# A change to a kernel

A Trainium2 kernel in raw Bass. Each change is traced through the code before it is run; then its result is given, and at the end why.

## The inputs

From the reference program:

~~~python
kernel_name = 'mk_gnn_preln_d2_gnn_r32_e39a25'
~~~

The reference program's inputs, by name, type and shape:

~~~text
x: float32 [3125, 128]
src: int32 [103125]
dst: int32 [103125]
edge_attr_64: float32 [103125, 64]
L0_gnn_W1: float32 [128, 256]
L0_gnn_a_src1: float32 [256]
L0_gnn_a_dst1: float32 [256]
L0_gnn_b1: float32 [256]
L0_gnn_W2: float32 [256, 128]
L0_gnn_a_src2: float32 [128]
L0_gnn_a_dst2: float32 [128]
L0_gnn_b2: float32 [128]
L1_gnn_W: float32 [128, 128]
L1_gnn_att_src: float32 [128]
L1_gnn_att_dst: float32 [128]
L1_gnn_bias: float32 [128]
L1_gnn_We: float32 [64, 128]
L1_gnn_be: float32 [128]
~~~

## The kernel

This version passes the check below. Parts that the changes do not touch are left out, as marked.

~~~python
from collections import namedtuple
from contextlib import ExitStack
import concourse.bass as bass
from concourse import mybir
def gat_stack_kernel(nc, x, edges, W1, a_src1, a_dst1, b1, W2, a_src2, a_dst2, b2,
                     W3, a_src3, a_dst3, b3, out):
    fp32, bf16 = mybir.dt.float32, mybir.dt.bfloat16
    i32, u8 = mybir.dt.int32, mybir.dt.uint8
    ALU, ACT, AX = mybir.AluOpType, mybir.ActivationFunctionType, mybir.AxisListType
    MAX_OVER_PARTITIONS = bass.bass_isa.ReduceOp.max
    N, D = x.shape
    E = edges.shape[0]
    H1 = W1.shape[1]
    KH = H1 // 128
    P = 125
    T = N // P
    WQ = 5
    NW = N // WQ
    WC = T * WQ
    WG = NW // P
    TW = P // WQ
    SLOTS = 256
    REAL = SLOTS - WQ
    KC = SLOTS // 128
    LANES = 4
    PAIR = LANES // KC
    EP = E // P
    SAMPLE = 33
    NS = EP // SAMPLE
    CAP = 254
    CT = 5
    NC = T // CT
    CD = CT * P
    CW = CD // WQ
    RING = 8
    LEAD = 5
    HW = D + 1
    AW = D + 2
    EX = EP + T
    U = 10
    EPS, SLOPE = 1e-5, 0.2
    SPAN_LIMIT = 100.0
    MAGIC = 12582912.0
    assert T * P == N and NW * WQ == N and WG * P == NW and EP * P == E and NS * SAMPLE == EP
    assert EX % U == 0 and WC == P
    WP = -(-P // PAIR) * PAIR
    SPLIT = (0, 26, 52, 78, 102, P)
    WMAX = 26
    COLS = 128
    OH = COLS * WMAX * KC
    x_v = x.rearrange("(t p) f -> p t f", p=P)
    out_v = out.rearrange("(t p) f -> p t f", p=P)
    rest_d = nc.dram_tensor("count_rest", (P, T, N), fp32).ap()
    g_d = nc.dram_tensor("g_lines", (3, T * P), fp32).ap()
    ext_d = nc.dram_tensor("ext_lines", (5, 2 * P), fp32).ap()
    ctx = ExitStack()
    with ctx:
        def sb(name, shape, dt=fp32):
            return ctx.enter_context(nc.sbuf_tensor(name, shape, dt))
        def sem(name):
            return ctx.enter_context(nc.semaphore(name))
        C = sb("C", [P, NW * WC], u8)
# ... lines 63 to 143 left out
        before = sc_b[0:P, 0:NS * NW].rearrange("p (k w) -> p k w", k=NS)
        NSL = WG * SLOTS
        def slot_plane(at):
            return scratch[0:P, at:at + NSL].rearrange("p (g e) -> p g e", g=WG)
# ... lines 148 to 180 left out
        ps = ctx.enter_context(nc.psum_tensor("ps", [128, 8 * 512], fp32))
        def tiles(at, n=CT, width=P, rows=P):
            return ps[0:rows, at:at + 128 * n].rearrange("p (t c) -> p t c", c=128)[:, :, 0:width]
        def acc_at(t):
            return 512 * (t // 3) + HW * (t % 3)
        ROWU, TOP1, TOP0, WORK, NEW = 1024, 1664, 2304, 3072, 3072
        ROWV = TOP1
        def work_at(i):
            return WORK + 128 * i
        def new_at(t):
            return NEW + 512 * (t // 3) + AW * (t % 3)
# ... lines 192 to 196 left out
        KEYS = (0, 1536)
        G0T = [3584 + 128 * t for t in range(4)] + [1920]
        HALF = [(0, 14, 0), (14, WMAX, 2048)]
# ... lines 200 to 293 left out
        rest_pe = sem("rest_pe")
        Steps = namedtuple("Steps", "top_done top_T top_max m_lin rows_ready pe_done raw_ready raw_used z_lin rz_ready "
                                    "x_ready ln_lin ln_stats ln_pool ln_ready g_ready feat_T feat_sb h1_ps h1_half "
                                    "h1_rest h1_sb new_ps new_sb res_lin")
        F = Steps(*(sem(name) for name in Steps._fields))
        K = Steps(*(sem("careful_" + name) for name in Steps._fields))
        N_WEIGHTS, N_CONSTS = 15, 7
        LAYERS = 3
        Q = LAYERS * NC
        AHEAD = 5
        PASS_AHEAD = 6
        FIRST = 4
        EARLY_TILES = 15
        LATE = 20
        FEAT_AT = (4, 4, 4, 4, 3)
        POOL_S = tuple(range(3, T, 2))
        NP = len(POOL_S)
        N_PROD = T - NP
        At = namedtuple("At", "tops chain kappa z stats pool pe act rest_pe rest_act")
        USUAL = (At(1, (3, 4, 5, 6), 6, (8, 9, 10), None, (14,), (12, 15, 21), (14, 17, 23), 18, 20),
                 At(1, (3, 4, 5, 6), 6, (8, 9, 10), (13, 14), (14, 19), (18, None, 21), (16, 20, 23), None, None),
                 At(1, (3, 4, 5, 6), 6, (8, 9, 10), None, (14, 17, 20), (None,) * 3, (None,) * 3, None, None))
        BEFORE_LAST = (At(1, (3, 4, 5, 6), 6, (8, 9, 10), None, (14,), (12, 14, 19), (13, 16, 21), 17, 18),
                       At(1, (3, 4, 5, 6), 6, (8, 9, 10), (13, 14), (14, 19), (17, None, 19), (16, 19, 21), None, None))
        TURN = (At(None, (1, 1, 2, 2), 3, (3, 3, 3), None, (11,), (7, 9, 13), (9, 12, 15), 11, 13),
                At(None, (1, 1, 2, 2), 3, (3, 3, 3), (8, 8), (11, 15), (14, None, 16), (13, 14, 17), None, None))
        EXPS = {(0, 0): 1, (1, 0): 2, (1, EARLY_TILES): 3, (1, LATE): 4, (2, 0): 5, (2, EARLY_TILES): 6, (2, LATE): 7}
        EXT_NO = (1, 2, 4)
        LINES = {(0, 0): 1, (1, 0): 2, (1, EARLY_TILES): 3, (2, 0): 4, (2, EARLY_TILES): 5}
        def turn(q):
            return q and q % NC == 0
        def post_at(q):
            L = (q - 1) // NC
            return TURN[L] if turn(q) else BEFORE_LAST[L] if q % NC == NC - 1 and L < 2 else USUAL[L]
        def in_odd(k):
            return k >= AHEAD and k % 2 == 1
        LAST_ODD = max(k for k in range(T) if in_odd(k))
        def top_at(q, k):
            if turn(q) and k >= LATE:
                return (21, 21, 22, 22, 23)[k - LATE]
            return (k - AHEAD) * (T - 3) // (T - 1 - AHEAD)
        def join_at(q):
            return top_at(q, T - 1) if turn(q) else top_at(q, T - 1) + 1
        def rows_at(q):
            return 23 if turn(q) else 22
        def pool_before(s):
            return sum(1 for i in POOL_S if i < s)
        def pool_no(q, s):
            return q * NP + pool_before(s)
        def prod_no(q, s):
            return q * N_PROD + s - pool_before(s)
        def pass_at(q, s):
            if turn(q) and s >= LATE:
                return q * T + 20 + (s - LATE) // 2
            return q * T + s - PASS_AHEAD
        def slot_free(n):
            s = n % T
            return n - RING if s < RING else n - (RING - 1) if s < T - 1 else n - (T - 1)
        block = ctx.enter_context(nc.Block())
        @block.sync
        def _(sp):
            sp.dma_start(edge_sb[:, :, :], edges.rearrange("(p k) c -> p k c", p=P)).then_inc(edges_in, 16)
            sp.dma_start(xr[:, :, :], x_v).then_inc(x_in, 16)
            sp.dma_start(w1[:, :], W1).then_inc(weights_in, 16)
            sp.dma_start(w2[:, :, 0:D], W2.rearrange("(k p) f -> p k f", p=128)).then_inc(weights_in, 16)
            sp.dma_start(w3[:, 0:D], W3).then_inc(weights_in, 16)
            for k in range(KH):
                sp.dma_start(b1c[:, k:k + 1], b1[128 * k:128 * (k + 1)].unsqueeze(1)).then_inc(weights_in, 16)
            for i, a in enumerate((a_src1, a_dst1)):
                for k in range(KH):
# ... lines 364 to 369 left out
            def store(c):
                sp.wait_ge(y_ready, c + 1)
                sp.dma_start(out_v[:, c * CT:(c + 1) * CT, :], xr[:, c * CT:(c + 1) * CT, :]).then_inc(out_done, 16)
            def write_lines(L, t0, t1):
                sp.wait_ge(g_done, LINES[L, t0])
                sp.dma_start(g_d[L, t0 * P:t1 * P].rearrange("(t p) -> p t", p=P), g_row[L % 2][:, t0:t1],
                             allow_slow_non_contiguous=True).then_inc(lines_stored, 16)
            def ga_load(q):
                L, c = q // NC, q % NC
                sp.wait_ge(lines_stored, 16 * LINES[L, 0 if L == 0 or c < EARLY_TILES // CT else EARLY_TILES])
                if q > 1:
                    sp.wait_ge(over_done, pool_no(q - 1, 0))
                    sp.wait_ge(ga_loaded, 16 * (q - 1))
                sp.dma_start(ga[q % 2], g_d[L, c * CD:(c + 1) * CD].unsqueeze(0).broadcast_to([P, CD])
                             ).then_inc(ga_loaded, 16)
            def exchange(e):
                sp.wait_ge(ext_ready, e + 1)
                sp.dma_start(ext_d[e, :].rearrange("(p i) -> p i", i=2), ext[:, :]).then_inc(ext_out, 16)
                sp.wait_ge(ext_out, 16 * (e + 1))
                sp.dma_start(ext_rows, ext_d[e, :].unsqueeze(0).broadcast_to([P, 2 * P])).then_inc(ext_in, 16)
# ... lines 390 to 392 left out
            for L in range(LAYERS):
# ... lines 394 to 401 left out
                if L < LAYERS - 1:
# ... lines 403 to 405 left out
                    ga_load((L + 1) * NC + 1)
                else:
                    for c in range(1, NC):
                        store(c)
# ... lines 410 to 438 left out
        def _(pool):
# ... lines 440 to 461 left out
            def norm_scalars(S, var, mean, r, nb, half, n):
                g.tensor_scalar(r, var, EPS, None, ALU.add).then_inc(S.ln_pool, 1)
                pool.wait_ge(S.ln_pool, n + 1)
                g.tensor_tensor(r, r, half, ALU.pow).then_inc(S.ln_pool, 1)
                g.tensor_scalar(nb, mean, -1.0, None, ALU.mult).then_inc(S.ln_pool, 1)
                pool.wait_ge(S.ln_pool, n + 3)
                g.tensor_tensor(nb, nb, r, ALU.mult).then_inc(S.ln_ready, 1)
            pool.wait_ge(F.ln_stats, 1)
            norm_scalars(F, mv[:, :, 1], mv[:, :, 0], rstd[:, :], nbias[:, :], neghalf[:, :], 0)
            def scalars(L):
# ... lines 472 to 479 left out
                pool.wait_ge(scal_lin, n + 1)
                g.tensor_scalar(margin, width, 0.5 if L else 0.0, None, ALU.mult).then_inc(scal_lin, 1)
                pool.wait_ge(scal_lin, n + 3)
                g.tensor_scalar(wide_ext[L % 2][:, :], extg[L % 2][:, :], margin, None, ALU.add).then_inc(scal_lin, 1)
# ... lines 484 to 487 left out
            def units(L, t0, t1):
                g.tensor_scalar(a_unit[L % 2][:, t0:t1], ab[L][:, t0:t1, 0], wide_ext[L % 2][:, 1:2], 1.0 / SPAN_LIMIT,
                                ALU.add, ALU.mult).then_inc(unit_ready, 1)
            def cuts(L, t0, t1):
                g.tensor_scalar(b_cut[L % 2][:, t0:t1], ab[L][:, t0:t1, 1], wide_ext[L % 2][:, 1:2], 1.0 - SLOPE,
                                ALU.min, ALU.mult).then_inc(cut_ready, 1)
            def backs(L, t0, t1, n):
                if t0 == 0:
                    pool.wait_ge(sig_ready, L + 1)
                    g.tensor_tensor(shift[L % 2][:, :], sigma[L % 2][:, :], tau[L % 2][:, :], ALU.add).then_inc(back_lin, 1)
                g.tensor_scalar(b_low[L % 2][:, t0:t1], ab[L][:, t0:t1, 1], wide_ext[L % 2][:, 1:2], None, ALU.subtract)
                pool.wait_ge(cut_ready, n + 1)
                g.tensor_tensor(b_rest[:, t0:t1], ab[L][:, t0:t1, 1], b_cut[L % 2][:, t0:t1],
                                ALU.subtract).then_inc(back_lin, 1)
                pool.wait_ge(back_lin, n + 1 + (L + 1))
                g.tensor_scalar(back_of[L % 2][:, t0:t1], b_rest[:, t0:t1], shift[L % 2][:, :], None,
                                ALU.subtract).then_inc(back_low, 1)
            def block_product(q, s):
                n, A = pool_no(q, s), slot[s]
                pool.wait_ge(rowmax_ok, n + 1)
                g.tensor_tensor(A, A, wide[n % 2], ALU.mult).then_inc(pool_done, 1)
            def scaled(S, q):
                pool.wait_ge(S.rz_ready, q + 1)
                pool.wait_ge(S.feat_T, min(q, NC))
                g.tensor_tensor(agg, raw[:, :, 0:D], rz[:, :].unsqueeze(2).broadcast_to([P, CT, D]),
                                ALU.mult).then_inc(S.raw_used, 1)
            def post(S, q, part, done):
                L, c = q // NC, q % NC
                xc = xr[:, c * CT:(c + 1) * CT, :]
                if L == 1 and part == 0:
                    scaled(S, q)
                    pool.wait_ge(S.raw_used, q + 1)
                    g.tensor_tensor(xc, xc, agg, ALU.add).then_inc(S.x_ready, 1)
                elif L == 1:
                    pool.wait_ge(S.ln_stats, c + 2)
                    pool.wait_ge(S.g_ready, c)
                    norm_scalars(S, mvc[:, :, 1], mvc[:, :, 0], rstd[:, 0:CT], nbias[:, 0:CT], neghalf[:, 0:CT], c * 3 + 3)
                elif part == 0:
                    scaled(S, q)
                elif part == 1:
                    pool.wait_ge(S.raw_used, q + 1)
                    g.tensor_tensor(xc, xc, agg, ALU.add).then_inc(S.res_lin, 1)
                else:
                    pool.wait_ge(S.res_lin, c + 1)
                    g.tensor_tensor(xc, xc, b3r[:, :].unsqueeze(1).broadcast_to([P, CT, D]),
                                    ALU.add).then_inc(done, 1)
            def scale_tiles(L, t0):
                t1 = t0 + CT
                pool.wait_ge(exps_ready, EXPS[L, 0 if t0 < EARLY_TILES else t0])
                pool.wait_ge(F.pe_done, (L * NC - 1) * T + t1)
                g.tensor_tensor(hB3[:, t0:t1, :], hA[:, t0:t1, :],
                                e_src[L % 2][:, t0:t1].unsqueeze(2).broadcast_to([P, CT, HW]),
                                ALU.mult).then_inc(y_scaled, 1)
            def last_bias():
                xc = xr[:, (NC - 1) * CT:T, :]
                pool.wait_ge(F.g_ready, NC)
                g.tensor_tensor(xc, xc, b3r[:, :].unsqueeze(1).broadcast_to([P, CT, D]), ALU.add).then_inc(b3_added, 1)
# ... lines 545 to 554 left out
            def chunk(q):
                L, c = q // NC, q % NC
                for s in range(T):
                    if q and s in post_at(q).pool:
                        post(F, q - 1, post_at(q).pool.index(s), y_ready)
                    if c == NC - 1 and L < LAYERS - 1:
                        if s == 11:
                            scalars(L + 1)
                            pool.wait_ge(scal_lin, 5 * (L + 2))
                            cuts(L + 1, 0, EARLY_TILES)
                            units(L + 1, 0, EARLY_TILES)
                            backs(L + 1, 0, EARLY_TILES, 2 * L + 1)
                        if s in (17, 21, 23):
                            scale_tiles(L + 1, (17, 21, 23).index(s) * CT)
                    if turn(q):
                        if s == 3:
                            pool.wait_ge(F.new_sb, q - 1)
                            units(L, EARLY_TILES, LATE)
                        if s == 5:
                            scale_tiles(L, EARLY_TILES)
                        if s == 21:
                            pool.wait_ge(F.new_sb, q)
                            cuts(L, EARLY_TILES, T)
                            units(L, LATE, T)
                            backs(L, EARLY_TILES, T, 2 * L)
                            scale_tiles(L, LATE)
                    if q == Q - 1 and s == 22:
                        last_bias()
                    if s in POOL_S:
                        block_product(q, s)
            for q in range(Q):
                chunk(q)
            def careful():
                pool.drain().then_inc(arrived, 1)
                pool.wait_ge(arrived, 5)
                pool.wait_ge(K.ln_stats, 1)
                norm_scalars(K, mv[:, :, 1], mv[:, :, 0], rstd[:, :], nbias[:, :], neghalf[:, :], 0)
                pool.wait_ge(careful_g0, 1)
                g.tensor_tensor(xr[:, :, :], xr[:, :, :], b2r[:, :].unsqueeze(1).broadcast_to([P, T, D]),
                                ALU.add).then_inc(careful_b2, 1)
                pool.wait_ge(careful_b2, 1)
                for L in range(LAYERS):
                    pool.wait_ge(careful_ext, L + 1)
                    g.partition_all_reduce(extg[0][:, :], ext[:, :], P, MAX_OVER_PARTITIONS).then_inc(careful_extg, 1)
# ... lines 599 to 605 left out
        def _(dve):
# ... lines 607 to 623 left out
            dve.wait_ge(start_lin, 1)
            v.tensor_scalar(start_i[:, :], start_f[:, :], 0.0, float(E - REAL), ALU.max,
                            ALU.min).then_inc(starts_ok, 1)
            v.memset(hA[:, :, D:HW], 1.0).then_inc(h_ones, 1)
# ... lines 628 to 654 left out
            def one_hots(t, part=None):
                c, i = t // CT, t % 2
                first, last_w = SPLIT[t % CT], SPLIT[t % CT + 1]
                w0, w1_ = 0, last_w - first
                if part is not None:
                    w0, w1_ = HALF[part][0], min(HALF[part][1], w1_)
                g0, g1 = w0 // PAIR, -(-w1_ // PAIR)
# ... lines 662 to 679 left out
            def extremes(L, t0, t1):
                a = ab[L][:, t0:t1, 0]
                v.tensor_scalar(a_neg[:, t0:t1], a, -1.0, None, ALU.mult).then_inc(ext_lin, 1)
                last = v.tensor_reduce(ext[:, 0:1], a, AX.X, ALU.max)
                return last
            def extremes_early(L):
                if L:
                    dve.wait_ge(F.new_sb, (L - 1) * NC + EARLY_TILES // CT)
                    dve.wait_ge(ext_out, 16 * (2 * L - 1))
                else:
                    dve.wait_ge(ab_ready, 1)
                t1 = EARLY_TILES if L else T
                extremes(L, 0, t1)
                dve.wait_ge(ext_lin, EXT_NO[L])
                v.tensor_reduce(ext[:, 1:2], a_neg[:, 0:t1], AX.X, ALU.max).then_inc(ext_ready, 1)
            def extremes_late(L):
                dve.wait_ge(F.new_sb, L * NC)
                dve.wait_ge(ext_out, 16 * 2 * L)
                extremes(L, EARLY_TILES, T)
                dve.wait_ge(ext_lin, EXT_NO[L] + 1)
                v.tensor_reduce(ext[:, 1:2], a_neg[:, EARLY_TILES:T], AX.X, ALU.max).then_inc(ext_ready, 1)
            def over_nodes(e, into, done):
                dve.wait_ge(ext_in, 16 * (e + 1))
                v.tensor_reduce(into[:, :], ext_rows.rearrange("p (n i) -> p i n", i=2), AX.X, ALU.max).then_inc(done, 1)
            def set_mode(L):
                width, ok = spread[L % 2][:, 0:1], within[:, 0:1]
# ... lines 706 to 719 left out
            def inverse_r(L, t0, t1):
                dve.wait_ge(exps_ready, EXPS[L, t0])
                v.reciprocal(r_inv[L % 2][:, t0:t1], r_src[L % 2][:, t0:t1]).then_inc(rinv_ready, 1)
# ... lines 723 to 728 left out
            def top_step(S, unit, q, s):
                counts = C5[:, q % NC, s, :]
                n = q * (T + 1)
                odd = in_odd(s)
                at_ = TOP1 if odd else TOP0
                top = ps[0:P, at_:at_ + CD]
                same = [k for k in range(s) if in_odd(k) == odd]
                if same:
                    dve.wait_ge(S.top_done, n + same[-1] + 1)
                elif q:
                    dve.wait_ge(S.top_done, n)
                if s == LAST_ODD and q:
                    dve.wait_ge(S.top_T, q)
                dest = top_a if s == LAST_ODD else top
                if same:
                    v.scalar_tensor_tensor(dest, counts, unit[:, s:s + 1], top, ALU.min, ALU.max).then_inc(S.top_done, 1)
                else:
                    v.tensor_scalar(dest, counts, unit[:, s:s + 1], None, ALU.min).then_inc(S.top_done, 1)
            def join_tops(S, q):
                dve.wait_ge(S.top_done, q * (T + 1) + T)
                v.tensor_tensor(top_a, top_a, ps[0:P, TOP0:TOP0 + CD], ALU.max).then_inc(S.top_done, 1)
            def maxima(S, q, part, scale, low):
                tc = slice(q % NC * CT, (q % NC + 1) * CT)
                if part == 0:
                    dve.wait_ge(S.top_T, q + 1)
                    v.tensor_reduce(mu[:, :], tiles(WORK), AX.X, ALU.max).then_inc(S.top_max, 1)
                elif part == 1:
                    dve.wait_ge(S.top_max, q + 1)
                    v.scalar_tensor_tensor(e_top[:, :], mu[:, :], scale, low[:, tc], ALU.mult, ALU.add).then_inc(S.m_lin, 1)
                elif part == 2:
                    dve.wait_ge(S.m_lin, 2 * q + 1)
                    v.scalar_tensor_tensor(m_top[:, :], e_top[:, :], SLOPE, e_top[:, :], ALU.mult,
                                           ALU.max).then_inc(S.m_lin, 1)
            def back_factor(q):
                L, c = q // NC, q % NC
                dve.wait_ge(F.m_lin, 2 * q + 2)
                dve.wait_ge(kappa_ready, q)
                v.scalar_tensor_tensor(back[:, :], m_top[:, :], -1.0, back_of[L % 2][:, c * CT:(c + 1) * CT], ALU.mult,
                                       ALU.add).then_inc(back_ready, 1)
            def fast_maxima(q, part):
                L, c = q // NC, q % NC
                if part == 1:
                    dve.wait_ge(back_low, LINES[L, 0 if L == 0 or c < EARLY_TILES // CT else EARLY_TILES])
                if part < 3:
                    maxima(F, q, part, SPAN_LIMIT, b_low[L % 2])
                else:
                    back_factor(q)
            def sums_inverse(S, q, part):
                z, r = zk[:, 1, :] if q // NC == LAYERS - 1 else zk[:, 0, :], zk[:, 2, :]
                scale = kappa[:, q % NC * CT:(q % NC + 1) * CT]
                if part == 0:
                    dve.wait_ge(S.raw_ready, q + 1)
                    v.tensor_tensor(zk[:, 0, :], raw[:, :, D], scale, ALU.mult).then_inc(S.z_lin, 1)
                elif part == 1:
                    dve.wait_ge(S.z_lin, 3 * q + 1)
                    if q // NC == LAYERS - 1:
                        v.tensor_scalar(z, zk[:, 0, :], 1e-16, None, ALU.add).then_inc(S.z_lin, 1)
                        dve.wait_ge(S.z_lin, 3 * q + 2)
                        v.reciprocal(r, z).then_inc(S.z_lin, 1)
                    else:
                        v.reciprocal(r, z).then_inc(S.z_lin, 2)
                else:
                    dve.wait_ge(S.z_lin, 3 * q + 3)
                    if q:
                        dve.wait_ge(S.raw_used, q)
                    v.tensor_tensor(rz[:, :], r, scale, ALU.mult).then_inc(S.rz_ready, 1)
            def statistics(S, q):
                c = q % NC
                dve.wait_ge(S.x_ready, c + 1)
                dve.wait_ge(S.ln_ready, c + 1)
                for t in range(CT):
                    last = v.bn_stats(bn6c[:, t, :], xr[:, c * CT + t, :])
                last.then_inc(S.ln_lin, 1)
            def aggregate(S, q):
                dve.wait_ge(S.ln_lin, q % NC + 2)
                for t in range(CT):
                    last = v.bn_aggr(mvc[:, t, :], bn6c[:, t, :])
                last.then_inc(S.ln_stats, 1)
            def product(q, s):
                L, c, n = q // NC, q % NC, q * T + s
                if n >= RING and n != T - 1:
                    dve.wait_ge(F.pe_done, slot_free(n))
                if turn(q) and s in (0, EARLY_TILES + 1, LATE):
                    dve.wait_ge(exps_ready, EXPS[L, s // CT * CT])
                dve.wait_ge(F.rows_ready, q + 1)
                v.scalar_tensor_tensor(slot[s].rearrange("p (t n) -> p t n", n=P), tiles(ROWU), r_src[L % 2][:, s:s + 1],
                                       C5[:, c, s, :].rearrange("p (t n) -> p t n", n=P),
                                       ALU.max, ALU.mult).then_inc(prod_done, 1)
            def next_top(q, k):
                L = q // NC
                if turn(q) and k in (0, EARLY_TILES, LATE):
                    dve.wait_ge(unit_ready, 3 * L - 1 + (0, EARLY_TILES, LATE).index(k))
                top_step(F, a_unit[L % 2], q, k)
            def chunk(q):
                L, c = q // NC, q % NC
                for s in range(T):
                    if s not in POOL_S:
                        product(q, s)
                    for k in range(AHEAD, T):
                        if top_at(q, k) == s:
                            next_top(q, k)
                    if s == join_at(q):
                        join_tops(F, q)
                    if q:
                        at_ = post_at(q)
                        for part in range(4):
                            if at_.chain[part] == s:
                                fast_maxima(q - 1, part)
                        if s == at_.z[0]:
                            dve.wait_ge(kappa_ready, q)
                        for part in range(3):
                            if s == at_.z[part]:
                                sums_inverse(F, q - 1, part)
                        if at_.stats and s == at_.stats[0]:
                            statistics(F, q - 1)
                        if at_.stats and s == at_.stats[1]:
                            aggregate(F, q - 1)
                    if c == NC - 1 and L < LAYERS - 1:
                        if s == 1:
                            extremes_early(L + 1)
                        if s == 6:
                            over_nodes(2 * L + 1, extg[(L + 1) % 2], extg_ready)
                        if s == 12:
                            inverse_r(L + 1, 0, EARLY_TILES)
                    if turn(q):
                        if s == 5:
                            inverse_r(L, EARLY_TILES, LATE)
                        if s == 19:
                            extremes_late(L)
                        if s == LATE:
                            inverse_r(L, LATE, T)
                    if L and c == 1 and s == 2:
                        over_nodes(2 * L, ext_all, all_ready)
                        set_mode(L)
                if q < Q - 1:
                    for k in range(AHEAD):
                        next_top(q + 1, k)
# ... lines 866 to 889 left out
            def general_counts():
                dve.wait_ge(flag_ok, 1)
                with dve.If(dve.value_load(general[0:1, 0:1], min_val=0, max_val=1)):
                    n = [0]
                    def then(ins):
                        n[0] += 1
                        ins.then_inc(gen_lin, 1)
                        dve.wait_ge(gen_lin, n[0])
# ... lines 898 to 916 left out
                    HAND = EX // U
# ... lines 918 to 944 left out
            def rest_steps(q):
                with dve.If(dve.value_load(general[0:1, 0:1], min_val=0, max_val=1)):
                    with dve.Fori(0, T) as s:
                        dve.wait_ge(rest_e, q * T + s + 1)
                        v.tensor_tensor(side_c, slot[LEAD - 1], side_c, ALU.max).then_inc(rest_mx, 1)
                        dve.wait_ge(rest_mx, q * T + s + 1)
                        dve.wait_ge(rest_in, 16 * (q * T + s + 1))
                        v.scalar_tensor_tensor(slot[LEAD - 1], side_c, 2.0, rest_sb, ALU.min,
                                               ALU.mult).then_inc(rest_p, 1)
            def careful_scalars(L):
# ... lines 955 to 961 left out
                dve.wait_ge(careful_lin, 4 * L + 1)
                v.tensor_reduce(ext[:, 1:2], a_neg[:, :], AX.X, ALU.max).then_inc(careful_ext, 1)
                dve.wait_ge(careful_extg, L + 1)
                most, least = extg[0][:, 0:1], extg[0][:, 1:2]
                v.tensor_tensor(span[:, 0:1], most, least, ALU.add).then_inc(careful_lin, 1)
                v.tensor_scalar(b_low[0][:, :], b, least, None, ALU.subtract)
                dve.wait_ge(careful_lin, 4 * L + 2)
                v.tensor_scalar(span[:, 1:2], span[:, 0:1], 1e-30, None, ALU.max).then_inc(careful_lin, 1)
                dve.wait_ge(careful_lin, 4 * L + 3)
                v.reciprocal(span[:, 2:3], span[:, 1:2]).then_inc(careful_lin, 1)
# ... lines 972 to 974 left out
            def careful_after(q, s):
                at_ = USUAL[q // NC]
                if s in at_.z:
                    sums_inverse(K, q, at_.z.index(s))
                if at_.stats and s == at_.stats[0]:
                    statistics(K, q)
                if at_.stats and s == at_.stats[1]:
                    aggregate(K, q)
            def careful_chunk(q):
# ... lines 984 to 990 left out
                if q:
                    dve.wait_ge(K.rows_ready, q)
                dve.wait_ge(K.m_lin, 2 * q + 2)
                v.tensor_tensor(uv[:, 0, :], b, m_top[:, :], ALU.subtract)
                v.scalar_tensor_tensor(uv[:, 1, :], b, SLOPE, m_top[:, :], ALU.mult, ALU.subtract).then_inc(uv_ready, 1)
                for s in range(T):
                    A, B, n = slot[s], side, q * T + s
                    dve.wait_ge(e_ready, n + 1)
                    v.tensor_tensor(B, A, B, ALU.max).then_inc(mx_done, 1)
                    dve.wait_ge(mx_done, n + 1)
                    v.scalar_tensor_tensor(A, B, 2.0, C5[:, c, s, :], ALU.min, ALU.mult).then_inc(p_ready, 1)
# ... lines 1002 to 1029 left out
        def _(act):
# ... lines 1031 to 1054 left out
            def counts_out(c, j):
                first, n = SPLIT[j], SPLIT[j + 1] - SPLIT[j]
                for i, (w0, w1_, at_) in enumerate(HALF):
                    w1_ = min(w1_, n)
                    act.wait_ge(half_ok[i], c * CT + j + 1)
                    rows = slice((first + w0) * WQ, (first + w1_) * WQ)
                    a_.activation(C5[:, c, :, rows].rearrange("p t (w q) -> p t w q", q=WQ),
                                  tiles(at_, w1_ - w0).rearrange("p w (t q) -> p t w q", q=WQ),
                                  ACT.Copy).then_inc(half_out[i], 1)
            def features_out(c):
                act.wait_ge(g0_T, c + 1)
                if c:
                    act.wait_ge(ab0_ps, c)
                a_.activation(featT0[:, 0:4 * P].rearrange("p (t n) -> p t n", n=P), tiles(G0T[0], 4, rows=D), ACT.Copy)
                a_.activation(featT0[:, 4 * P:CT * P], ps[0:D, G0T[4]:G0T[4] + P], ACT.Copy).then_inc(g0_sb, 1)
                if c == NC - 1:
                    act.wait_ge(ab0_ps, NC)
                    a_.activation(ab[0][:, :, :], ps[0:P, AB0:AB0 + 2 * T].rearrange("p (t i) -> p t i", i=2),
                                  ACT.Copy).then_inc(ab_ready, 1)
            def exps_src(L, t0, t1):
                a = ab[L][:, t0:t1, 0]
                a_.activation(r_src[L % 2][:, t0:t1], a, ACT.Exp, bias=sigma[L % 2][:, :], scale=-(1.0 - SLOPE))
                a_.activation(e_src[L % 2][:, t0:t1], a, ACT.Exp, bias=tau[L % 2][:, :]).then_inc(exps_ready, 1)
            def exps_dst(L, t0, t1):
                act.wait_ge(cut_ready, LINES[L, t0])
                a_.activation(g_row[L % 2][:, t0:t1], b_cut[L % 2][:, t0:t1], ACT.Exp,
                              bias=sigma[L % 2][:, :]).then_inc(g_done, 1)
# ... lines 1082 to 1090 left out
            def copy_featT(S, q):
                act.wait_ge(S.feat_T, q + 1)
                a_.activation(featT.rearrange("p (t n) -> p t n", n=P), tiles(WORK, rows=D),
                              ACT.Copy).then_inc(S.feat_sb, 1)
            def hidden(S, c):
                act.wait_ge(S.h1_ps, c + 1)
                for k in range(KH):
                    a_.activation(h1T[:, k, 0:4 * P].rearrange("p (t n) -> p t n", n=P),
                                  tiles(work_at(4 * k), 4, rows=128), ACT.Relu, bias=b1c[:, k:k + 1]).then_inc(S.h1_half, 1)
            def hidden_rest(S, c):
                act.wait_ge(S.h1_rest, c + 1)
                for k in range(KH):
                    last = a_.activation(h1T[:, k, 4 * P:CT * P], ps[0:128, work_at(k):work_at(k) + P], ACT.Relu,
                                         bias=b1c[:, k:k + 1])
                last.then_inc(S.h1_sb, 1)
            def new_features(S, q):
                L, c = q // NC, q % NC
                act.wait_ge(S.new_ps, q + 1)
                for i, (t0, t1) in enumerate(((0, 3), (3, CT))):
                    tc = slice(c * CT + t0, c * CT + t1)
                    a_.activation(hA[:, tc, 0:D], new3[i][:, :, 0:D], ACT.Copy)
                    last = a_.activation(ab[L + 1][:, tc, :], new3[i][:, :, D:AW], ACT.Copy)
                last.then_inc(S.new_sb, 1)
            def normalise(S, c):
                act.wait_ge(S.ln_ready, c + 2)
                act.wait_ge(S.feat_T, NC + c)
                for t in range(CT):
                    last = a_.activation(gn[:, t, :], xr[:, c * CT + t, :], ACT.Relu, bias=nbias[:, t:t + 1],
                                         scale=rstd[:, t:t + 1])
                last.then_inc(S.g_ready, 1)
# ... lines 1121 to 1136 left out
            def move_sums(q, halves):
                if q:
                    act.wait_ge(F.raw_used, q)
                if halves:
                    act.wait_ge(acc_half, q + 1)
                else:
                    act.wait_ge(F.pe_done, (q + 1) * T)
                a_.activation(raw[:, 0:3, :], acc3[0], ACT.Copy).then_inc(raw_half, 1)
                if halves:
                    act.wait_ge(F.pe_done, (q + 1) * T)
                a_.activation(raw[:, 3:CT, :], acc3[1], ACT.Copy).then_inc(F.raw_ready, 1)
            def factors(q):
                c = q % NC
                act.wait_ge(back_ready, q + 1)
                a_.activation(kappa[:, c * CT:(c + 1) * CT], back[:, :], ACT.Exp).then_inc(kappa_ready, 1)
            def row_maximum(q, s):
                L, c, n, A = q // NC, q % NC, q * T + s, slot[s]
                k = pool_no(q, s)
                if s == POOL_S[0]:
                    if q:
                        act.wait_ge(ga_loaded, 16 * q)
                    else:
                        act.wait_ge(ga_ready, 1)
                    if turn(q):
                        act.wait_ge(rinv_ready, 3 * L - 1)
                if turn(q) and s - 2 < EARLY_TILES <= s:
                    act.wait_ge(rinv_ready, 3 * L)
                if turn(q) and s - 2 < LATE <= s:
                    act.wait_ge(rinv_ready, 3 * L + 1)
                if n >= RING:
                    act.wait_ge(F.pe_done, slot_free(n))
                a_.activation(A, ga[q % 2], ACT.Relu, bias=-1.0, scale=r_inv[L % 2][:, s:s + 1]).then_inc(over_done, 1)
                if k > 1:
                    act.wait_ge(pool_done, k - 1)
                a_.activation(wide[k % 2], C5[:, c, s, :], ACT.Copy)
                act.wait_ge(over_done, k + 1)
                a_.activation(A, A, ACT.Identity, bias=r_src[L % 2][:, s:s + 1],
                              scale=r_src[L % 2][:, s:s + 1]).then_inc(rowmax_ok, 1)
            def scale_features(s):
                a_.activation(hB3[:, s, :], hA[:, s, :], ACT.Copy, scale=e_src[0][:, s:s + 1]).then_inc(h_scaled, 1)
            def chunk(q):
                L, c = q // NC, q % NC
                for s in range(T):
                    if q == 0 and s + FIRST < T:
                        scale_features(s + FIRST)
                    if q:
                        if s == 0:
                            move_sums(q - 1, True)
                        if s == post_at(q).kappa:
                            factors(q - 1)
                        after_sums(F, q - 1, post_at(q), s)
                    if c == NC - 1 and L < LAYERS - 1:
                        if s == 10:
                            act.wait_ge(sig_ready, L + 2)
                            exps_dst(L + 1, 0, EARLY_TILES)
                            exps_src(L + 1, 0, EARLY_TILES)
                        if s == T - 1:
                            act.wait_ge(F.new_sb, q)
                            exps_src(L + 1, EARLY_TILES, LATE)
                    if turn(q):
                        if s == post_at(q).act[2]:
                            act.wait_ge(F.new_sb, q)
                            exps_src(L, LATE, T)
                        if s == 22:
                            exps_dst(L, EARLY_TILES, T)
                    for i in (q, q + 1):
                        for p in POOL_S:
                            if i < Q and pass_at(i, p) == q * T + s:
                                row_maximum(i, p)
            act.wait_ge(half_out[0], T + 1)
            act.wait_ge(half_out[1], T + 1)
            act.wait_ge(exps_ready, 1)
            act.wait_ge(h_ones, 1)
            for s in range(FIRST):
                scale_features(s)
            act.wait_ge(rinv_ready, 1)
            act.wait_ge(ga_rows, 1)
            a_.activation(ga[0].rearrange("p (t n) -> p t n", n=P), tiles(WORK), ACT.Copy).then_inc(ga_ready, 1)
            for p in POOL_S:
                if pass_at(0, p) < 0:
                    row_maximum(0, p)
            for q in range(Q):
                chunk(q)
            move_sums(Q - 1, True)
            factors(Q - 1)
            def exps(A, B, a, al, out_sem):
                a_.activation(A.rearrange("p (t n) -> p t n", n=P), tiles(ROWU), ACT.Exp, bias=a)
                a_.activation(B.rearrange("p (t n) -> p t n", n=P), tiles(ROWV), ACT.Exp,
                              bias=al).then_inc(out_sem, 1)
            def rest_steps(q):
                with act.If(act.value_load(general[0:1, 0:1], min_val=0, max_val=1)):
                    act.wait_ge(K.pe_done, q * T + LEAD)
                    with act.Fori(0, T) as s:
                        act.wait_ge(rest_pe, q * T + s + 1)
                        one = bass.ds(s, 1)
                        exps(slot[LEAD - 1], side_c, ab[q // NC][:, one, 0], a_leak[:, one], rest_e)
            def careful_sums(q):
                act.wait_ge(K.pe_done, (q + 1) * T)
                if q:
                    act.wait_ge(K.raw_used, q)
                a_.activation(raw[:, 0:3, :], acc3[0], ACT.Copy)
                a_.activation(raw[:, 3:CT, :], acc3[1], ACT.Copy).then_inc(K.raw_ready, 1)
            def careful_chunk(q):
                L, c = q // NC, q % NC
                act.wait_ge(K.rows_ready, q + 1)
                for s in range(T):
                    n = q * T + s
# ... lines 1244 to 1278 left out
        def _(pe):
# ... lines 1280 to 1323 left out
            def attention_terms(c):
                for t in range(CT):
                    n = AB0 + 2 * (c * CT + t)
                    last = mm(ps[0:P, n:n + 2], featT0[:, P * t:P * (t + 1)], w1v[:, :], start=True, stop=True)
                last.then_inc(ab0_ps, 1)
            pe.wait_ge(keys_sb, 2)
            def features(c):
                pe.wait_ge(half_out[0], c * CT + FEAT_AT[c] + 1)
                if c == 0:
                    pe.wait_ge(g0_ready, 1)
                    pe.wait_ge(flag_ok, 1)
                for t in range(CT):
                    last = tr(ps[0:D, G0T[t]:G0T[t] + P], hA[:, c * CT + t, 0:D], ident[0:P, 0:P])
                last.then_inc(g0_T, 1)
                pe.wait_ge(g0_sb, c + 1)
                attention_terms(c)
                if c == NC - 1:
                    pe.wait_ge(ab_ready, 1)
# ... lines 1342 to 1346 left out
            def top_transpose(S, q):
                pe.wait_ge(S.top_done, (q + 1) * (T + 1))
                if q:
                    pe.wait_ge(S.top_max, q)
                for t in range(CT):
                    last = tr(ps[0:P, work_at(t):work_at(t) + P], top_a[:, P * t:P * (t + 1)], ident[0:P, 0:P])
                last.then_inc(S.top_T, 1)
            def fast_rows(q):
                L, c = q // NC, q % NC
                if c == 0:
                    pe.wait_ge(g_done, LINES[L, 0])
                elif L and c == EARLY_TILES // CT:
                    pe.wait_ge(g_done, LINES[L, EARLY_TILES])
                if q:
                    pe.wait_ge(prod_done, prod_no(q, 0))
                for t in range(CT):
                    if t == CT - 1 and q:
                        pe.wait_ge(F.top_done, q * (T + 1))
                    last = tr(ps[0:P, ROWU + 128 * t:ROWU + 128 * t + P],
                              g_row[L % 2][:, c * CT + t:c * CT + t + 1].broadcast_to([P, P]), ident[0:P, 0:P])
                last.then_inc(F.rows_ready, 1)
            def copied_rows():
                for t in range(CT):
                    last = tr(ps[0:P, work_at(t):work_at(t) + P],
                              g_row[0][:, t:t + 1].broadcast_to([P, P]), ident[0:P, 0:P])
                last.then_inc(ga_rows, 1)
            def products(A, feat, out_sem, opens, closes, drained=0):
                for t in range(CT):
                    if drained and t == 0:
                        pe.wait_ge(raw_half, drained)
                    if drained and t == 3:
                        pe.wait_ge(F.raw_ready, drained)
                    last = mm(ps[0:P, acc_at(t):acc_at(t) + HW], A[:, P * t:P * (t + 1)], feat,
                              start=opens and t in (0, 3), stop=closes, skip_group_check=True)
                last.then_inc(out_sem, 1)
            def last_products(q):
                for t0, t1 in ((0, 3), (3, CT)):
                    for s in (T - 2, T - 1):
                        for t in range(t0, t1):
                            last = mm(ps[0:P, acc_at(t):acc_at(t) + HW], slot[s][:, P * t:P * (t + 1)],
                                      hB3[:, s, :], start=False, stop=s == T - 1, skip_group_check=True)
                        if t1 == CT:
                            last.then_inc(F.pe_done, 1)
                    if t1 < CT:
                        last.then_inc(acc_half, 1)
            def feat_transposes(S, q):
                if q // NC == 0:
                    pe.wait_ge(S.raw_used, q + 1)
                else:
                    pe.wait_ge(S.g_ready, q % NC + 1)
                pe.wait_ge(S.top_max, q + 1)
                source = (agg, gn)[q // NC]
                for t in range(CT):
                    last = tr(ps[0:D, work_at(t):work_at(t) + P], source[:, t, :], ident[0:P, 0:P])
                last.then_inc(S.feat_T, 1)
            def hidden(S, c):
                pe.wait_ge(S.feat_sb, c + 1)
                for k in range(KH):
                    for t in range(4):
                        o = work_at(4 * k + t)
                        last = mm(ps[:, o:o + P], w1[:, 128 * k:128 * (k + 1)], featT[:, P * t:P * (t + 1)],
                                  start=True, stop=True, skip_group_check=True)
                last.then_inc(S.h1_ps, 1)
            def hidden_rest(S, c):
                pe.wait_ge(S.h1_half, KH * c + 1)
                for k in range(KH):
                    o = work_at(k)
                    last = mm(ps[:, o:o + P], w1[:, 128 * k:128 * (k + 1)], featT[:, P * 4:P * CT],
                              start=True, stop=True, skip_group_check=True)
                last.then_inc(S.h1_rest, 1)
            def new_features(S, q):
                L, c = q // NC, q % NC
                if L == 0:
                    pe.wait_ge(S.h1_sb, c + 1)
                else:
                    pe.wait_ge(S.feat_sb, q + 1)
                for t in range(CT):
                    o = ps[0:P, new_at(t):new_at(t) + AW]
                    if L == 0:
                        for k in range(KH):
                            last = mm(o, h1T[:, k, P * t:P * (t + 1)], w2[:, k, :], start=(k == 0),
                                      stop=(k == KH - 1))
                    else:
                        last = mm(o, featT[:, P * t:P * (t + 1)], w3[:, :], start=True, stop=True)
                last.then_inc(S.new_ps, 1)
            def after_sums(S, q, at_, s):
                L = q // NC
                if s == at_.pe[0]:
                    feat_transposes(S, q)
                if L == 0 and s == at_.pe[1]:
                    hidden(S, q)
                if L == 0 and s == at_.rest_pe:
                    hidden_rest(S, q)
                if s == at_.pe[2]:
                    new_features(S, q)
            def chunk(q):
                L, c = q // NC, q % NC
                for s in range(T):
                    if s in POOL_S:
                        pe.wait_ge(pool_done, pool_no(q, s) + 1)
                    else:
                        pe.wait_ge(prod_done, prod_no(q, s) + 1)
                    if q == 0:
                        pe.wait_ge(h_scaled, s + 1)
                    elif c == 0 and s % CT == 0:
                        pe.wait_ge(y_scaled, (L - 1) * NC + s // CT + 1)
                    if s < T - 2:
                        products(slot[s], hB3[:, s, :], F.pe_done, s == 0, False, q if s == 0 else 0)
                    elif s == T - 1:
                        last_products(q)
                    if q:
                        if s == post_at(q).tops:
                            if 1 < q <= 2 * NC:
                                pe.wait_ge(F.new_sb, q - 1)
                            if q == 1:
                                pe.wait_ge(ga_ready, 1)
                            top_transpose(F, q - 1)
                        after_sums(F, q - 1, post_at(q), s)
                    if s == rows_at(q) and q < Q - 1:
                        fast_rows(q + 1)
                    if s == T - 1 and c == NC - 1:
                        if L < LAYERS - 1:
                            pe.wait_ge(F.new_sb, q)
                        top_transpose(F, q)
# ... lines 1471 to 1476 left out
            def general_counts():
                pe.wait_ge(flag_ok, 1)
                with pe.If(pe.value_load(general[0:1, 0:1], min_val=0, max_val=1)):
                    HAND = EX // U
# ... lines 1481 to 1496 left out
            def careful_rows(q):
                pe.wait_ge(uv_ready, q + 1)
                if q:
                    pe.wait_ge(e_ready, q * T)
                for i, at_ in enumerate((ROWU, ROWV)):
                    for t in range(CT):
                        last = tr(ps[0:P, at_ + 128 * t:at_ + 128 * t + P],
                                  uv[:, i, t:t + 1].broadcast_to([P, P]), ident[0:P, 0:P])
                last.then_inc(K.rows_ready, 1)
            def rest_steps(q):
                with pe.If(pe.value_load(general[0:1, 0:1], min_val=0, max_val=1)):
                    with pe.Fori(0, T) as s:
                        pe.wait_ge(rest_p, q * T + s + 1)
                        products(slot[LEAD - 1], hB3[:, bass.ds(s, 1), :].rearrange("p o f -> p (o f)"),
                                 rest_pe, False, False)
            def careful_chunk(q):
# ... lines 1513 to 1515 left out
                if 1 <= q <= 2 * NC:
                    pe.wait_ge(K.new_sb, q - 1 if c else q)
                top_transpose(K, q)
                careful_rows(q)
# ... lines 1520 to 1532 left out
            def careful():
                pe.drain().then_inc(arrived, 1)
                pe.wait_ge(arrived, 5)
                general_counts()
                pe.wait_ge(counts_done, 1)
                for L in range(LAYERS):
                    for c in range(NC):
                        careful_chunk(L * NC + c)
                    for s in range(T):
                        after_sums(K, L * NC + NC - 1, USUAL[L], s)
# ... lines 1543 to 1545 left out
def kernel(**inputs):
# ... lines 1547 to 1562 left out
    aps = {n: nc.dram_tensor("in_" + n, a.shape, mb.dt.from_np(a.dtype), kind="ExternalInput").ap()
           for n, a in arrays.items()}
    out = nc.dram_tensor("out", inputs["x"].shape, mb.dt.float32, kind="ExternalOutput").ap()
# ... lines 1566 to 1569 left out
~~~

## The check

Each version is built for the chip and then run in the instruction-level simulator with its race detector on. The run must end, and the outputs must be finite and agree with the reference within bounds. A version can fail by a data race, a semaphore race, a deadlock, NaN or inf, wrong values, a read of memory that it has not written, or a refusal by the build. The simulator fills memory that was never written with NaN and refuses most reads of bytes that still belong to an earlier tile.

## Change 1, to the kernel above

~~~diff
--- before.py
+++ after.py
@@ -306,9 +306,7 @@
         EARLY_TILES = 15
         LATE = 20
         FEAT_AT = (4, 4, 4, 4, 3)
-        POOL_S = tuple(range(3, T, 2))
-        NP = len(POOL_S)
-        N_PROD = T - NP
+        POOL_FIRST = (3, 1, 0)
         At = namedtuple("At", "tops chain kappa z stats pool pe act rest_pe rest_act")
         USUAL = (At(1, (3, 4, 5, 6), 6, (8, 9, 10), None, (14,), (12, 15, 21), (14, 17, 23), 18, 20),
                  At(1, (3, 4, 5, 6), 6, (8, 9, 10), (13, 14), (14, 19), (18, None, 21), (16, 20, 23), None, None),
@@ -322,6 +320,9 @@
         LINES = {(0, 0): 1, (1, 0): 2, (1, EARLY_TILES): 3, (2, 0): 4, (2, EARLY_TILES): 5}
         def turn(q):
             return q and q % NC == 0
+        def pool_tiles(q):
+            return tuple(range(POOL_FIRST[0 if turn(q) else q // NC], T, 2))
+        POOL_OF = tuple(pool_tiles(q) for q in range(Q))
         def post_at(q):
             L = (q - 1) // NC
             return TURN[L] if turn(q) else BEFORE_LAST[L] if q % NC == NC - 1 and L < 2 else USUAL[L]
@@ -336,15 +337,15 @@
             return top_at(q, T - 1) if turn(q) else top_at(q, T - 1) + 1
         def rows_at(q):
             return 23 if turn(q) else 22
-        def pool_before(s):
-            return sum(1 for i in POOL_S if i < s)
         def pool_no(q, s):
-            return q * NP + pool_before(s)
+            return sum(len(POOL_OF[i]) for i in range(q)) + sum(1 for i in POOL_OF[q] if i < s)
         def prod_no(q, s):
-            return q * N_PROD + s - pool_before(s)
+            return q * T + s - pool_no(q, s)
         def pass_at(q, s):
             if turn(q) and s >= LATE:
                 return q * T + 20 + (s - LATE) // 2
+            if q and turn(q - 1) and s < PASS_AHEAD:
+                return q * T + max(s - PASS_AHEAD, LATE + 2 - T)
             return q * T + s - PASS_AHEAD
         def slot_free(n):
             s = n % T
@@ -580,7 +581,7 @@
                             scale_tiles(L, LATE)
                     if q == Q - 1 and s == 22:
                         last_bias()
-                    if s in POOL_S:
+                    if s in POOL_OF[q]:
                         block_product(q, s)
             for q in range(Q):
                 chunk(q)
@@ -822,8 +823,10 @@
             def chunk(q):
                 L, c = q // NC, q % NC
                 for s in range(T):
-                    if s not in POOL_S:
+                    if s not in POOL_OF[q]:
                         product(q, s)
+                    elif s == 0:
+                        dve.wait_ge(F.rows_ready, q + 1)
                     for k in range(AHEAD, T):
                         if top_at(q, k) == s:
                             next_top(q, k)
@@ -1152,7 +1155,7 @@
             def row_maximum(q, s):
                 L, c, n, A = q // NC, q % NC, q * T + s, slot[s]
                 k = pool_no(q, s)
-                if s == POOL_S[0]:
+                if s == POOL_OF[q][0]:
                     if q:
                         act.wait_ge(ga_loaded, 16 * q)
                     else:
@@ -1200,8 +1203,8 @@
                         if s == 22:
                             exps_dst(L, EARLY_TILES, T)
                     for i in (q, q + 1):
-                        for p in POOL_S:
-                            if i < Q and pass_at(i, p) == q * T + s:
+                        for p in POOL_OF[i] if i < Q else ():
+                            if pass_at(i, p) == q * T + s:
                                 row_maximum(i, p)
             act.wait_ge(half_out[0], T + 1)
             act.wait_ge(half_out[1], T + 1)
@@ -1212,7 +1215,7 @@
             act.wait_ge(rinv_ready, 1)
             act.wait_ge(ga_rows, 1)
             a_.activation(ga[0].rearrange("p (t n) -> p t n", n=P), tiles(WORK), ACT.Copy).then_inc(ga_ready, 1)
-            for p in POOL_S:
+            for p in POOL_OF[0]:
                 if pass_at(0, p) < 0:
                     row_maximum(0, p)
             for q in range(Q):
@@ -1442,7 +1445,7 @@
             def chunk(q):
                 L, c = q // NC, q % NC
                 for s in range(T):
-                    if s in POOL_S:
+                    if s in POOL_OF[q]:
                         pe.wait_ge(pool_done, pool_no(q, s) + 1)
                     else:
                         pe.wait_ge(prod_done, prod_no(q, s) + 1)
~~~

### Trace

1. Hunks in order.
- POOL_S, NP and N_PROD give way to POOL_FIRST = (3, 1, 0).
- `pool_tiles`/`POOL_OF` give each q its own Pool tiles; `turn(q)` picks 3.
- `pool_no`, `prod_no` recounted; `pass_at` gets a clamp after a turn.
- Pool `chunk`: `block_product` on POOL_OF[q] (slots, wide, pool_done).
- DVE `chunk`: `product` on the others, and a bare `rows_ready` wait if s = 0 belongs to Pool.
- `row_maximum`: first-tile waits (ga_loaded, rinv_ready) keyed on POOL_OF[q][0].
- ACT `chunk` and prologue: issue loops.
- PE `chunk`: chooses pool_done or prod_done.

2. Constants. WC = 5T = 125 gives T = 25, Q = 15. POOL_OF: q = 0..4 use 3,5..23 (11 tiles); q = 5 and 10 the same; q = 6..9 use 1,3..23 (12); q = 11..14 use 0,2..24 (13). `turn(0)` is 0, so q = 0 takes index 0, as intended.

3. Are the counts right? `pool_no(q,s)` is the number of Pool tiles before (q,s), and `q*T + s - pool_no` is the number of DVE tiles before it. pool_no(6,1) = 66, pool_no(11,0) = 66+48+11 = 125, pool_no(12,0) = 138. prod_no(11,0) = 275-125 = 150, prod_no(11,1) = 275+1-126 = 150: tile 0 is Pool's, so tile 1 is DVE product 150. PE waits for that number plus 1. The numbers match the increments.

4. Does ACT issue `row_maximum` in pool_no order? It must, for `over_done >= k+1`. Normal tile: qT+s-6. q = 0: 3 and 5 have negative passes, handled in the prologue. q = 10: 19 at 13, 21 at 20, 23 at 21. q = 11: tiles 0 and 2 clamp to position 22 of chunk 10, tile 4 to 23, tile 6 at position 0 of chunk 11. Without the clamp tile 0 would go at 19, before 21 and 23. q = 6: tiles 1 and 3 at 22, tile 5 at 24. q = 12: tile 0 at 19 of chunk 11, after (11,24) at 18. Every position falls in chunk i or i-1, which the loop `for i in (q, q + 1)` covers. Each tile is issued once and in order.

5. Slot reuse. `slot_free` implies slots s%8 for s < 24 and a separate one for 24. (11,0): n = 275, waits pe_done >= 267, so (10,16), the former user of that slot, is read. (11,2) waits 269, hence (10,18). (11,24): waits 275, all of chunk 10. The DVE-to-ACT change of writer is ordered, since PE waited for prod_done before reading and ACT waits for PE. DVE's (11,1) waits 268, covering (10,17), a Pool tile. The slot declarations are not printed; the printed waits cover every earlier user that the numbering shows.

6. What did DVE's `product(q,0)` order besides its own read? It waits `rows_ready >= q+1`. ROWU tile 4 is at 1024+512 = 1536, bank 3; TOP1 = 1664 is in bank 3 too. DVE at s = 0 runs `next_top(q,5)`, since top_at(q,5) = 0, and k = 5 is odd, so it writes TOP1. Could PE's transpose into bank 3 meet it? The new `elif s == 0: dve.wait_ge(F.rows_ready, q + 1)` stands before that step, so the collision the Trainium skill's PSUM page warns of cannot occur. The `next_top(q+1, k)` for k < 5 issued earlier use TOP0 = 2304, bank 4 on. In layer 1 tile 0 stays a DVE product, with its wait.

7. Next rows: `fast_rows(q+1)` waits prod_done prod_no(q+1,0) and, before tile 4, top_done (q+1)*26. For q = 11 PE stands at s = 22 and needs the last DVE product, tile 23, which needs pe_done >= 275+16, and the join at DVE s = 23. Neither needs PE past 22. DVE has no tile 24 there, so this is no harder than before. All readers of the rows that `fast_rows` writes to ROWU are DVE products and are counted.

8. wide[k%2]: ACT waits pool_done >= k-1, so product k-2 has read the buffer. Can ACT deadlock against Pool? (11,0) at ACT 10/22 needs (10,21); (11,2) at 22 needs (10,23), whose row maximum was at 21; Pool's work at s = 21 needs new_sb 10 and exps 7, both issued by ACT at 17. ACT `exps_dst` at 22 precedes the row maxima in program order. (11,4) at 23 needs product (11,0), whose row maximum is at 22; it also waits pe_done 271, tile 20 of chunk 10, whose hB3 comes from Pool at 21. (12,0) at ACT 11/19 needs product (11,22), whose maximum was at 16; Pool's posts at 14, 17, 20 need rz_ready from DVE at 10, fed by ACT `factors` at 6. No cycle.

9. Layer 1: (7,1) at ACT 6/20 needs pe_done 168, tile 17 of chunk 6, and product (6,21). PE's `feat_transposes` at 18 needs ACT's normalise at 16; new features at 21 need ACT at 20, where `after_sums` is called before the row maxima. The body of ACT's `after_sums` is left out, but its call stands first. (7,3) at 22 needs tile 19 only. Closed.

10. Steady even tiles: (12,18) at ACT 12 needs Pool through tile 14, so post part 0 at 14, which needs DVE 8..10. (12,24) at 18 needs tile 20 and post part 2 at 20, which waits on Pool's own res_lin. PE's `last_products` at s = 24 waited both prod_done for 23 and pool_done for 24.

11. Tables. In `row_maximum`, `rinv_ready` waits occur only on turns: first tile 3, then 15 (13 < 15 <= 15), then 21 (19 < 20 <= 21). Turns keep start 3, so the conditions still fire once each. (6,1), (11,0) and (11,24) read columns those waits already covered; r_src likewise, since DVE waited exps_ready before each inverse. Product's `s in (0, 16, 20)` are all DVE tiles on turns.

12. ga: `ga_load(q)` waits over_done >= pool_no(q-1,0), all readers in q-2. ACT waits ga_loaded 16q at tile 0, 1 or 3. (12,0) needs it at 11/19, three positions earlier than tile 3 did. Its load needs over_done 125 (the maxima through chunk 10) and the late lines, written after ACT 10/22. Part of SP's order is left out; even a store of chunk 10 ahead of it would need only Pool post 20, reached with maxima from ACT 12.

13. Operands: in `row_maximum` and `block_product` ACT and Pool touch only SBUF (slots, wide, C5, ga, r_inv and r_src), with unchanged shapes; relu(ga*r_inv-1)*r_src+r_src stays max(ga, r_src). No printed use of POOL_S, NP or `pool_before` remains. Several bodies (`after_sums`, `last_result`, `careful`) are partly left out and support no conclusion.

14. Weighing. No fault was found. The riskiest new access is DVE's TOP1 write at s = 0 in layer 2, beside PE's row tile in bank 3; the added rows_ready wait closes it. Next is the doubled position 22 after a turn, where Pool can always advance. The forecast is a pass.

Verdict before the run: it passes the check (chance of passing: 83 in 100).

### Result

The version passed the check. It also gave the right result on a Trainium2 chip.

## Why change 1 passed

A near version failed with a data race:

~~~text
PsumBankConflict: PSUM bank conflict (core 0): DVE WRITE(ps) and the earlier PE WRITE(ps) both use PSUM bank 3, partitions 0-31, and nothing orders them: the earlier instruction is PE instruction #3111 and engine DVE is only synchronized with PE instructions through #3076.
Prior Instruction I-14872 :  PE Matmult wait:S[top_done]>=286 out=[dt.float32@ps_set+1536:[[4096, 125], [1, 125]]] in=[dt.float32@ident_set:[[128, 125], [1, 125]], dt.float32@g_row0_set+9:[[25, 125], [0, 125]]] start_tensor_calc=True stop_tensor_calc=True is_transpose=True tile_size=(128, 128) tile_position=(0, 0)  update:S[rows_ready]++1
[cut]
~~~

From that version to this one:

~~~diff
--- before.py
+++ after.py
@@ -826,4 +826,6 @@
                     if s not in POOL_OF[q]:
                         product(q, s)
+                    elif s == 0:
+                        dve.wait_ge(F.rows_ready, q + 1)
                     for k in range(AHEAD, T):
                         if top_at(q, k) == s:
~~~

The risk is the DVE queue at s = 0 in layer 2. `POOL_FIRST = (3, 1, 0)` gives tile 0 of q = 11..14 to Pool, so `product(q, 0)` goes, and with it the only printed DVE wait on `F.rows_ready` for q + 1 ahead of the top steps. In the same slot `top_at(q, 5)` is 0. Tile 5 is odd with no earlier odd tile, so `top_step` waits only for DVE's own `top_done` and writes TOP1, columns 1664 to 2288, starting in bank 3. PE's fifth row transpose in `fast_rows` writes from 1024 + 512 = 1536, also bank 3.

The line `dve.wait_ge(F.rows_ready, q + 1)` under `elif s == 0:` restores the order. The near version lacks exactly that. Its message gives a DVE write against a PE Matmult at `ps_set+1536`, waiting `top_done>=286` = 11·26 and reading `g_row0_set+9`: q = 11, t = 4. It names no DVE instruction; `next_top(11, 5)` is the likely one. The message decides the near case. The Trainium skill's PSUM page likewise bars two engines from one bank and quadrant at once. Before the change, `product(q, 0)` held the wait.

The order of row maxima after a turn is held by the clamp in `pass_at`.

The trace in hindsight. The forecast was right, and step 6 decided it: it names the lost wait, TOP1, bank 3 and the line that closes it.

Step 9 is false in "(7,3) at 22 needs tile 19 only": k = 79, so it also waits `pool_done` >= 78, product (6,23), whose maximum is issued at position 17.

Step 12 is false in "Its load needs over_done 125 ... and the late lines": q = 12 has c = 2 < 3, so `ga_load` waits 16·`LINES[2, 0]` = 16·4, the early lines. Only SP's order, partly left out, could put the late ones first.

Step 5 rests on unprinted slot declarations, step 9 on `after_sums`. The pass settles slot reuse, the wide buffers and the suspected deadlocks for the simulator.

To carry over. When a tile's compute step moves to another engine, list the waits that the removed step carried for later instructions on its old queue, and check by PSUM bank, not by address, what those instructions write.
